# A change to a kernel

A Trainium2 kernel in raw Bass. Each change is traced through the code before it is run; then its result is given, and at the end why.

## The inputs

From the reference program:

~~~python
kernel_name = 'mk_seq_postln_d2_jaxref_r4_8a5948'
~~~

The reference program's inputs, by name, type and shape:

~~~text
L0_attn_x: float32 [4, 1024, 256]
L0_attn_Wq: float32 [256, 256]
L0_attn_Wk: float32 [256, 256]
L0_attn_Wv: float32 [256, 512]
L0_attn_Wg: float32 [256, 512]
L0_attn_Wgk1: float32 [256, 16]
L0_attn_Wgk2: float32 [16, 256]
L0_attn_bgk2: float32 [256]
L0_attn_Wo: float32 [512, 256]
L0_attn_rms_w: float32 [128]
L0_ffn_ln_gamma: float32 [256]
L0_ffn_ln_beta: float32 [256]
L0_ffn_router_w: float32 [8, 256]
L0_ffn_gate_up_w: float32 [8, 1536, 256]
L0_ffn_down_w: float32 [8, 256, 768]
L0_ffn_shared_gate_up_w: float32 [512, 256]
L0_ffn_shared_down_w: float32 [256, 256]
L1_attn_Wq: float32 [512, 256]
L1_attn_bq: float32 [512]
L1_attn_Wk: float32 [512, 256]
L1_attn_bk: float32 [512]
L1_attn_Wv: float32 [256, 256]
L1_attn_bv: float32 [256]
L1_attn_Wo: float32 [256, 256]
L1_attn_bo: float32 [256]
L1_attn_head_norm_w: float32 [16, 16]
L1_attn_lq1: float32 [16, 16]
L1_attn_lk1: float32 [16, 16]
L1_attn_lq2: float32 [16, 16]
L1_attn_lk2: float32 [16, 16]
L1_ffn_Wr: float32 [256, 8]
L1_ffn_Wi: float32 [8, 256, 256]
L1_ffn_Wo: float32 [8, 256, 256]
~~~

## The kernel

This version passes the check below. Parts that the changes do not touch are left out, as marked.

~~~python
from collections import namedtuple
from contextlib import ExitStack
import numpy as np
import concourse.bass as bass
from concourse import mybir
F32 = mybir.dt.float32
BF16 = mybir.dt.bfloat16
F32R = mybir.dt.float32r
I32 = mybir.dt.int32
U32 = mybir.dt.uint32
NT = 71
ALU = mybir.AluOpType
ACT = mybir.ActivationFunctionType
AX = mybir.AxisListType.X
# ... lines 15 to 59 left out
def gla(nc, A, K, PS, D, own):
    ctx = ExitStack()
    S = GLA(K.banks[0])
# ... lines 63 to 73 left out
    GAM, BET, RW = sb("GAM", [128, 256]), sb("BET", [128, 256]), sb("RW", [128, 2, 32])
    SEL = sb("SEL", [128, 16])
    TRI, MSK = sb("TRI", [128, 128]), sb("MSK", [128, 128], I32)
    XTS = [sb(f"XTS{i}", [128, 2, 4, 128]) for i in range(2)]
    XS = [sb(f"XS{i}", [128, 4, 256]) for i in range(2)]
    NTT = sb("NTT", [128, 2, 4, 128])
    XG = sb("XG", [128, 512])
    GA, GE, GG = sb("GA", [128, 1024]), sb("GE", [128, 1024]), sb("GG", [128, 1024])
    EP, EM = sb("EP", [128, 2, 512]), sb("EM", [128, 2, 512])
    QG = sb("QG", [128, 2, 512])
    KD, KG = sb("KD", [128, 2, 512]), sb("KG", [128, 2, 512])
    KZ = sb("KZ", [128, 4, 256])
    V = sb("V", [128, 4, 512])
    AT = sb("AT", [128, 16, 128])
    SG = sb("SG", [128, 4, 512])
    Y, YT = sb("Y", [128, 4, 512]), sb("YT", [128, 16, 128])
    ST8 = sb("S", [128, 2, 2, 4, 128])
    SQ = sb("SQ", [128, 128])
    WIN = [sb(f"WIN{i}", [128, 1536]) for i in HALF]
    WPH = [sb(f"WPH{i}", [128, 1536], F16) for i in HALF]
    WPL = [w[:].bitcast(F16)[:, 0:1536] for w in WIN]
    SS, SL, SR = sb("SS", [128, 16]), sb("SL", [128, 16]), sb("SR", [128, 16])
    raw = {n: (Y if n in "qv" else YT)[:].rearrange("p a b -> p (a b)")[:, c:c + 2 * w].rearrange("p (k w) -> p k w", k=2)
           for n, c, w in (("q", 0, 256), ("k", 0, 256), ("v", 1024, 512), ("g", 1024, 512))}
    squares = [GA[:, 0:512], GA[:, 512:1024], GE[:, 0:512], GE[:, 512:1024]]
    finished = {0: 1, 2: 2, 1: 3, 3: 4}
    xt_ld, xs_ld, xs_st = (S.g_xt0, S.g_xt1), (S.g_xs0, S.g_xs1), (S.g_st0, S.g_st1)
    piece_ld, piece_st = (S.g_ws0, S.g_ws1), (S.g_wst0, S.g_wst1)
    nth = lambda t: 16 * (t // 2 + 1)
    scale_of = lambda n: 2 * (n // 3) + n % 3 if n % 3 < 2 else 16 + n // 3
    ctx.close()
    turned = [list(range(8))]
    for t in range(8):
        turned.append([turned[-1][r] for r in (1, 2, 6, 3, 4, 5, 7, 0)])
    def out_banks(t):
        places = ((7, 0, 5, 6), (5, 6), (5, 6)) if t < 8 else ((3, 4, 6, 7), (3, 4), (6, 7))
        return (*([turned[t][i] for i in p] for p in places), turned[t][5 if t < 8 else 3])
    def logit_bank(u):
        return turned[u + 2][0] if u < 6 else out_banks(u + 1)[3]
    def sp(e, side):
        for d, n in ((K.EPS, "c_eps"), (K.IDN, "c_idn"), (K.IREV, "c_irev"), (W1, "wgk1")):
            e.dma_start(d[:], A[n]).then_inc(S.g_ld_first, 16)
        e.dma_start(XTS[0][:].rearrange("p k b s -> p (k b) s"), A["xt"][0]).then_inc(S.g_xt0, 16)
        e.dma_start(W2[:], A["wgk2"]).then_inc(S.g_ld_first, 16)
        for n in "qkvg":
            e.dma_start(raw[n], A[f"w{n}0"]).then_inc(S.g_ld_w, 16)
        for d, n in ((TRI, "c_tri"), (MSK, "c_msk"), (RMS, "rms"), (WO, "wo0")):
            e.dma_start(d[:], A[n]).then_inc(S.g_ld_tri, 16)
        e.dma_start(XTS[1][:].rearrange("p k b s -> p (k b) s"), A["xt"][1]).then_inc(S.g_xt1, 16)
        for t in HALF:
            e.dma_start(XS[t][:], x_in[:, :, t, :]).then_inc(xs_ld[t], 16)
        for d, n in ((GAM, "gam"), (BET, "bet"), (RW, "rw"), (SEL, "c_sel")):
            e.dma_start(d[:], A[n]).then_inc(S.g_ld_out, 16)
        def weights(n):
            if n > 1:
                e.wait_ge(piece_st[n % 2], 32 * (n // 2))
            j = 1536 * (n % 3)
            e.dma_start(WIN[n % 2][:], A["we"][n // 3][:, j:j + 1536]).then_inc(piece_ld[n % 2], 16)
        def pairs(n):
            j = n % 3
            e.wait_ge(S.wplo, n + 1)
            for d, o in ((WPH, (0, 1536, 6144)[j]), (WPL, (3072, 4608, 7680)[j])):
                e.dma_start(D.WP[n // 3][:, o:o + 1536], d[n % 2][:, 0:1536]).then_inc(piece_st[n % 2], 16)
        weights(0)
        weights(1)
        e.wait_ge(S.g_ld_out, 64)
        for d, n in ((D.XR[0:128, :], 256), (D.XN[0:128, 0:256], 256), (D.XN[0:128, 256:260], 4)):
            e.dma_start(d, GAM[:, 0:n]).then_inc(S.g_nst, 16)
        for t in range(9):
            if t == 8:
                side.ahead_experts(e)
            if t > 0:
                pairs(3 * t - 1)
            if t < 6:
                e.wait_ge(S.xlo, t + 1)
                e.wait_ge(S.pe_x1, t + 1)
                e.dma_start(XTS[t % 2][:].rearrange("p k b s -> p (k b) s"), A["xt"][t + 2]).then_inc(xt_ld[t % 2], 16)
            if t < 8:
# ... lines 152 to 159 stand in the diff
                u = t - 1
                e.wait_ge(S.mv, 2 * u + 2)
                e.dma_start(x_out[:, :, u, :], XS[u % 2][:]).then_inc(xs_st[u % 2], 16)
            if t < 7:
                weights(3 * t + 3)
            if t > 0:
                if u + 2 < 8:
                    e.wait_ge(xs_st[u % 2], nth(u))
                    e.wait_ge(S.nr, u + 1)
                    e.dma_start(XS[u % 2][:], x_in[:, :, u + 2, :]).then_inc(xs_ld[u % 2], 16)
                e.wait_ge(S.nr, u + 1)
                e.dma_start(xn_out[:, :, u, :], nav[:, :, u, :]).then_inc(S.g_nst, 16)
    def pool(e):
        for d, z in ((AT, 0.0), (ST8, 0.0)):
            e.memset(d[:], z).then_inc(S.g_cleared, 1)
        for t in range(9):
            u = t - 1
            if t < 8:
                for h in HALF:
                    lastc = EP[:, h, :].rearrange("p (c s) -> p c s", s=64)[:, :, 63:64].to_broadcast([128, 8, 64])
                    e.wait_ge(S.kd, 2 * t + h + 1)
                    e.wait_ge(S.ep, 2 * t + h + 1)
                    if t > 0:
                        e.wait_ge(S.pe_kz, 2 * t)
                    e.tensor_tensor(KG[:, h, :].rearrange("p (c s) -> p c s", s=64), KD[:, h, :].rearrange("p (c s) -> p c s", s=64),
                                    lastc, ALU.mult).then_inc(S.kg, 1)
                if t == 0:
                    e.wait_ge(S.g_ld_tri, 64)
                    e.tensor_scalar(WO[:], WO[:], RMS[:, 0:1], None, ALU.mult).then_inc(S.wor, 1)
    def act(e, side):
        def explog():
            e.preload_act_table_set("natural_log_exp_and_others")
        def high(n):
            c, w, p = scale_of(n), WIN[n % 2], WPH[n % 2]
            e.wait_ge(piece_ld[n % 2], 16 * (n // 2 + 1))
            if n > 1:
                e.wait_ge(piece_st[n % 2], 32 * (n // 2))
            k = own.act.on(e.activation(p[:], w[:], ACT.Square, accum_out=K.WSS[:, c:c + 1]))
            e.wait_ge(own.act.sem, k)
            k = own.act.on(e.activation(K.WSC[:, c:c + 1], K.WSS[:, c:c + 1], ACT.Ln, bias=K.EPS[:, 3:4], scale=2.0 ** -30))
            e.wait_ge(own.act.sem, k)
            k = own.act.on(e.activation(K.WSC[:, c:c + 1], K.WSC[:, c:c + 1], ACT.Exp, scale=-0.5))
            e.wait_ge(own.act.sem, k)
            e.activation(p[:], w[:], ACT.Copy, scale=K.WSC[:, c:c + 1]).then_inc(S.wphi, 1)
        def turned_logits(u):
            e.wait_ge(S.pe_x1, u + 3)
            e.wait_ge(S.pe_lg, u)
            e.activation(XG[:, 256:512], PS[:, logit_bank(u), 256:512], ACT.Copy).then_inc(S.xg, 1)
        def gate_rows(t):
            e.wait_ge(S.pe_x1, t + 1)
            if t > 0:
                e.wait_ge(S.pe_g2, 2 * t)
            n = 512 if t > 1 else 256
            e.activation(XG[:, 0:n], PS[:, turned[t][0], 0:n], ACT.Identity, bias=K.EPS[:, 4:5], scale=1.0).then_inc(S.xg, 1)
        def roots(t, p):
            c = slice(8 * p, 8 * p + 8)
            e.wait_ge(S.sm, 4 * t + 2 * p + 2)
            rsqrt(e, own.act, K, SR[:, c], SS[:, c], SL[:, c], 1.0 / 128, 0).then_inc(S.sr, 1)
        for t in range(9):
            u = t - 1
            bank = turned[t]
            yt_bank = out_banks(t)[0]
            if t == 0:
                e.wait_ge(S.g_xt0, 16)
                e.activation(XTH[:], XTS[0][:], ACT.Copy).then_inc(S.xhi, 1)
                e.wait_ge(S.g_ld_w, 64)
                for n in "qkvg":
                    e.activation(WH[n][0][:], raw[n], ACT.Copy).then_inc(S.whi, 1)
            if t < 8:
                if t == 0:
                    gate_rows(0)
                explog()
                for p in HALF:
                    kb, c = bank[5 + p], slice(512 * p, 512 * p + 512)
                    e.wait_ge(S.pe_g2, 2 * t + p + 1)
# ... lines 235 to 293 left out
                rsqrt(e, own.act, K, K.RS[:, 0:4], K.MV[:, 0:4, 1], K.LV[:, 0:4], 1.0, 0).then_inc(S.rs, 1)
            if t < 8:
                if t < 7:
                    e.wait_ge(xt_ld[(t + 1) % 2], nth(t + 1))
                    e.wait_ge(S.pe_g, 4 * t + 4)
                    e.activation(XTH[:], XTS[(t + 1) % 2][:], ACT.Copy).then_inc(S.xhi, 1)
            if t == 8:
                side.silu(e, 1, 0)
                side.silu(e, 1, 1)
                turned_logits(7)
            if t < 8:
                high(3 * t + 2)
                if t == 0:
                    e.wait_ge(S.g_ld_out, 64)
                    for i, d in enumerate((GAM, BET)):
                        n = own.act.on(e.activation(GE[:, 256 * i:256 * i + 256], d[:], ACT.Square, accum_out=K.GBN[:, i:i + 1]))
                    e.wait_ge(own.act.sem, n)
                if t > 0:
                    for k in HALF:
                        e.wait_ge(S.pe_nt, 2 * u + k + 1)
                        if u > 0:
                            e.wait_ge(S.pe_x1, u + 2)
                        e.activation(NTT[:, k], rows(PS[:, out_banks(t)[2][k], :]), ACT.Copy).then_inc(S.ntt, 1)
                for b in QUAD:
                    e.wait_ge(S.pe_o, 8 * t + 4 + finished[b])
                    e.wait_ge(S.gg, 2 * t + 2)
                    if t == 7 and b == 3:
                        e.wait_ge(S.sm, 4 * t + 1)
                    e.activation(squares[0] if t == 7 and b == 3 else squares[b], PS[:, bank[(3, 4, 7, 0)[b]], :], ACT.Square).then_inc(S.sq, 1)
                    if b == 2:
                        roots(t, 0)
                if t == 7:
                    side.turned_x(e, 0)
                else:
                    gate_rows(t + 1)
                roots(t, 1)
    def dve(e, side):
        def low(n):
            c, w, h, l = scale_of(n), WIN[n % 2], WPH[n % 2], WPL[n % 2]
            e.wait_ge(S.wphi, n + 1)
            e.scalar_tensor_tensor(out=l, in0=w[:], scalar=K.WSC[:, c:c + 1], in1=h[:], op0=ALU.mult, op1=ALU.subtract).then_inc(S.wplo, 1)
        for t in range(9):
            u = t - 1
            bank = turned[t]
            _, wo_bank, nt_bank, lg_bank = out_banks(t)
            xu = [XS[u % 2][:, b, :] for b in QUAD]
            if t == 0:
                e.wait_ge(S.xhi, 1)
                e.tensor_tensor(XTL[:], XTS[0][:], XTH[:].bitcast(F32), ALU.subtract).then_inc(S.xlo, 1)
                for i, n in enumerate("qkvg"):
                    e.wait_ge(S.whi, i + 1)
                    e.tensor_tensor(WH[n][1][:], raw[n], WH[n][0][:].bitcast(F32), ALU.subtract).then_inc(S.wlo, 1)
            if t < 8:
                for p in HALF:
                    c = slice(512 * p, 512 * p + 512)
                    e.wait_ge(S.ga, 2 * t + p + 1)
                    if t > 0:
                        e.wait_ge(S.pe_tri, 2 * t)
                    e.scalar_tensor_tensor(out=GG[:, c], in0=PS[:, bank[5 + p], :], scalar=0.0, in1=GA[:, c],
                                           op0=ALU.min, op1=ALU.subtract).then_inc(S.gg, 1)
                for h in HALF:
                    e.wait_ge(S.ep, 2 * t + h + 1)
                    e.wait_ge(S.pe_qk, 4 * t + h + 1)
                    if t > 0:
                        e.wait_ge(S.pe_o, 8 * t)
                    e.scalar_tensor_tensor(out=QG[:, h, :], in0=PS[:, bank[1 + h], :], scalar=0.125, in1=EP[:, h, :],
                                           op0=ALU.mult, op1=ALU.mult).then_inc(S.qg, 1)
                    e.wait_ge(S.em, 2 * t + h + 1)
                    e.wait_ge(S.pe_qk, 4 * t + 2 + h + 1)
                    if t > 0:
                        e.wait_ge(S.pe_at, 4 * t)
                        e.wait_ge(S.kg, 2 * t)
                    e.tensor_tensor(KD[:, h, :], PS[:, bank[3 + h], :], EM[:, h, :], ALU.mult).then_inc(S.kd, 1)
            for p in HALF:
                if t > 0:
                    e.wait_ge(S.pe_wo, 2 * u + p + 1)
# ... lines 370 to 377 stand in the diff
            if t == 8:
                side.gate_up(e, 0, 1)
            if t < 8:
                for h in HALF:
                    for hh in HALF:
                        i = 2 * h + hh
                        e.wait_ge(S.pe_at, 4 * t + i + 1)
                        if t == 0:
                            e.wait_ge(S.g_cleared, 1)
                            e.wait_ge(S.g_ld_tri, 64)
                        else:
                            e.wait_ge(S.pe_ob, t)
                        for p in HALF:
# ... lines 391 to 402 stand in the diff
                e.wait_ge(S.rs, 2 * u + 2)
                if u == 0:
                    e.wait_ge(S.g_ld_out, 64)
                for b in QUAD:
                    n = own.dve.on(e.scalar_tensor_tensor(out=nav[:, b, u, :], in0=xu[b], scalar=K.MV[:, b, 0:1], in1=GAM[:], op0=ALU.subtract, op1=ALU.mult))
                for b in QUAD:
                    e.wait_ge(own.dve.sem, n - 3 + b)
                    a = e.scalar_tensor_tensor(out=nav[:, b, u, :], in0=nav[:, b, u, :], scalar=K.RS[:, b:b + 1], in1=BET[:], op0=ALU.mult, op1=ALU.add)
                a.then_inc(S.nr, 1)
            def bring_logits(u):
                e.wait_ge(S.pe_lg, u + 1)
                e.tensor_copy(lgv[:, :, u, :].rearrange("p (h j) e -> p h j e", h=2),
                              PS[:, logit_bank(u), 0:32].rearrange("p (j h e) -> p h j e", j=2, h=2)).then_inc(S.lg, 1)
            def gated(b):
                for hd in QUAD:
                    c = slice(128 * hd, 128 * hd + 128)
                    e.wait_ge(S.sr, 2 * t + b // 2 + 1)
                    e.wait_ge(S.sga, 4 * t + b + 1)
                    if t > 0:
                        e.wait_ge(S.pe_yt, 4 * t)
                    a = e.scalar_tensor_tensor(out=Y[:, b, c], in0=PS[:, bank[(3, 4, 7, 0)[b]], c],
                                               scalar=SR[:, 4 * b + hd:4 * b + hd + 1], in1=SG[:, b, c], op0=ALU.mult, op1=ALU.mult)
                a.then_inc(S.yy, 1)
            def turn_out():
                for k in HALF:
                    e.wait_ge(S.pe_nt, 2 * u + k + 1)
                    e.wait_ge(S.pe_lg, u)
                    e.tensor_copy(NTT[:, k], rows(PS[:, nt_bank[k], :])).then_inc(S.ntt, 1)
            if t < 8:
                for c in HALF:
                    for h in HALF:
                        for b in QUAD:
                            i = 16 * t + 8 * c + 4 * h + b
                            ecol = EP[:, h, 128 * b + 64 * c + 63:128 * b + 64 * c + 64]
                            e.wait_ge(S.pe_sk, 2 * t + h + 1)
                            if c == 1:
                                e.wait_ge(S.pe_o, 8 * t + 4)
                            if i >= 8:
                                e.wait_ge(S.ss, i - 7)
                            else:
                                e.wait_ge(S.g_cleared, 2)
                            e.scalar_tensor_tensor(out=ST8[:, 1 - c, h, b, :], in0=ST8[:, c, h, b, :], scalar=ecol,
                                                   in1=PS[:, bank[(5, 1)[c] + h], 128 * b:128 * b + 128], op0=ALU.mult, op1=ALU.add).then_inc(S.ss, 1)
                if t < 7:
                    e.wait_ge(S.xhi, t + 2)
                    e.tensor_tensor(XTL[:], XTS[(t + 1) % 2][:], XTH[:].bitcast(F32), ALU.subtract).then_inc(S.xlo, 1)
                for b in QUAD:
                    src = squares[0] if t == 7 and b == 3 else squares[b]
                    e.wait_ge(S.sq, 4 * t + b + 1)
                    if t > 0:
                        e.wait_ge(S.sr, 2 * t - 1 + b // 2)
                    e.tensor_reduce(SS[:, 4 * b:4 * b + 4], src.rearrange("p (h v) -> p h v", h=4), AX, ALU.add).then_inc(S.sm, 1)
                    if b == 2:
                        gated(0)
                        gated(1)
                gated(2)
                gated(3)
                if t > 0:
                    bring_logits(u)
                if t < 7:
                    low(3 * t + 2)
            else:
                side.gate_up(e, 1, 0)
                side.gate_up(e, 1, 1)
                turn_out()
            if t == 8:
                bring_logits(7)
            if t == 7:
                side.gate_up(e, 0, 0)
                low(23)
    def pe(e, side):
        idn = K.IDN
        def project(o, n, b, k, start, stop):
            return mm3(e, o, XTH[:, k, b, :], XTL[:, k, b, :], WH[n][0][:, k, :], WH[n][1][:, k, :], start, stop)
        def strips(o, w, x):
# ... lines 478 to 492 left out
        for t in range(9):
# ... lines 494 to 581 left out
            if t < 8:
                for h in HALF:
                    e.wait_ge(S.qg, 2 * t + 2)
                    e.wait_ge(S.kd, 2 * t + 2)
                    for b in QUAD:
                        c = slice(128 * b, 128 * b + 128)
                        for hh in HALF:
                            r = slice(64 * hh, 64 * hh + 64)
                            a = e.matmul(PS[:, bank[1 + 2 * h + hh], c], KD[r, h, c], QG[r, h, c], start=True, stop=True)
# ... lines 591 to 630 left out
            if t < 8:
                for h in HALF:
                    e.wait_ge(S.kz, 2 * t + 2)
                    e.wait_ge(S.sga, 4 * t + h + 3)
                    for b in QUAD:
                        for c in HALF:
                            r = slice(64 * c, 64 * c + 64)
                            for hh in HALF:
                                hd = 2 * h + hh
                                a = e.matmul(PS[64 * hh:64 * hh + 64, bank[(5, 1)[c] + h], 128 * b:128 * b + 128],
                                             KZ[r, b, 64 * hd:64 * hd + 64], V[r, b, 128 * hd:128 * hd + 128], start=True, stop=True)
                    a.then_inc(S.pe_sk, 1)
                for c in HALF:
                    if c == 1 and t > 0:
                        turn_out()
                    for f in HALF:
                        if f:
                            e.wait_ge(S.pe_of, 2 * (2 * t + c + 1))
                        for n in QUAD:
# ... lines 650 to 654 left out
                            for b, hh in ((j, f), (2 + j, 1 - f)):
                                hd, r = 2 * h + hh, slice(64 * hh, 64 * hh + 64)
# ... lines 657 to 685 left out
class Vector:
# ... lines 687 to 697 left out
    def red(self, o, x, op):
        self.wait()
        return self.put(self.e.tensor_reduce(o, x, AX, op))
# ... lines 701 to 723 left out
def turned_weights(sb):
    parts = [[sb(f"WW{n}{i}", [128, 2, 512], F32R) for i in HALF] for n in "HL"]
    tables = [sb(f"CS{i}", [128, 2, 1024], F32) for i in HALF]
    return namedtuple("Turned", "high low raw squares tables")(
        parts[0], parts[1], [tables[0][:, :, 512 * i:512 * i + 512] for i in HALF], [tables[1][:, :, 512 * i:512 * i + 512] for i in HALF], tables)
LARGEST = 2.0 ** 13
MOE = group("""m_ld_cnt m_ld_shared m_ld_we m_ld_first m_xr0 m_xr1 m_st0 m_st1 m_one m_gex
    pe_snt pe_sup pe_sdn pe_cnt pe_xt pe_up pe_ht pe_dn
    snt ssu shs sxa lgs probs chosen gap gexp te gex rev gat hot pe_ss qs qr xsc xih wgt hots pe_idx idx xit si hh scl hs ht htl yo
    ww_ld ww_sq ww_ab ww_hi ww_lo pe_ww ww_mx ww_rt ww_cq cs_ld ww_cs""")
def moe(nc, A, K, PS, D, own, before):
    ctx = ExitStack()
    S = MOE(K.banks[1])
# ... lines 737 to 761 left out
    MW, MB, RW, BD, CQ = (sb(n, [128, 2]) for n in ("MW", "MB", "RTW", "BD", "CQ"))
# ... lines 763 to 853 left out
    def pool(e):
# ... lines 855 to 870 left out
        for s in range(NT + 6):
            if s < NT:
# ... lines 873 to 891 left out
    def act(e):
# ... lines 893 to 919 left out
        def high(s):
            e.wait_ge(S.pe_xt, s + 1)
            e.wait_ge(S.xsc, 3)
            if s > 1:
                e.wait_ge(S.pe_up, s - 1)
# ... lines 925 to 927 left out
        def prepare(s):
# ... lines 929 to 931 left out
            if s in (6, 7):
                e.wait_ge(S.ww_mx, 1)
# ... lines 934 to 936 left out
            if s == 12:
                e.wait_ge(S.ww_mx, 3)
                n = own.act.on(e.activation(RW[:], MW[:], ACT.Ln, scale=256.0))
                e.wait_ge(own.act.sem, n)
                e.activation(RW[:], RW[:], ACT.Exp, scale=0.5).then_inc(S.ww_rt, 1)
            if 15 <= s < 19:
# ... lines 943 to 945 left out
                e.wait_ge(S.pe_ww, 2)
# ... lines 947 to 957 left out
        for s in range(NT + 1):
            if s + 1 < NT:
                high(s + 1)
            if s < NT:
                gu = PS[:, 3 * (s % 2):3 * (s % 2) + 3, :].rearrange("p k s -> p (k s)")
                e.wait_ge(S.pe_up, s + 1)
                if s > 0:
                    e.wait_ge(S.hh, s)
# ... lines 966 to 968 left out
            if s < NT:
# ... lines 970 to 985 left out
    def dve(e):
# ... lines 987 to 1008 left out
        e.tensor_reduce(QNS[:, 2:3], PS[:, 7, 0:16], AX, ALU.add).then_inc(S.qs, 1)
# ... lines 1010 to 1052 left out
        def places(k):
# ... lines 1054 to 1075 left out
        def scales():
# ... lines 1077 to 1079 left out
            v.wait()
            v.put(e.scalar_tensor_tensor(out=UN[:], in0=UN[:], scalar=2.0 ** -30, in1=QNS[:, 2:3], op0=ALU.mult, op1=ALU.mult))
            v.put(e.tensor_scalar(IFD[:], QNS[:, 3:4], 2.0 ** -30, None, ALU.mult))
            v.put(e.reciprocal(POSR[:, 0:24], K.WSC[:]))
            v.wait()
            v.put(e.reciprocal(GSC[:], UN[:]))
            v.wait()
            v.put(e.tensor_scalar(ISC, ISC, GSC[:, 0:1], None, ALU.mult))
            for k in HALF:
                v.tt(CT, TE[:].unsqueeze(2).to_broadcast([128, 72, 8]), CNT[:, 233:241].unsqueeze(1).to_broadcast([128, 72, 8]), ALU.is_equal)
                v.tt(CT, CT, ISC.rearrange("p (x k) -> p k x", k=2)[:, k].unsqueeze(1).to_broadcast([128, 72, 8]), ALU.mult)
                v.wait()
                e.tensor_reduce(XSC[:, k, :], CT, AX, ALU.add).then_inc(S.xsc, 1)
                e.wait_ge(S.xsc, k + 1)
            v.tt(CT, TE[:].unsqueeze(2).to_broadcast([128, 72, 8]), CNT[:, 233:241].unsqueeze(1).to_broadcast([128, 72, 8]), ALU.is_equal)
            v.tt(CT, CT, ISD.unsqueeze(1).to_broadcast([128, 72, 8]), ALU.mult)
            v.wait()
            e.tensor_reduce(HSC[:], CT, AX, ALU.add).then_inc(S.xsc, 1)
            e.wait_ge(S.xsc, 3)
        hidden(3)
        tiles(0)
        added(3)
        places(0)
        hidden(4)
        added(4)
        tiles(1)
        places(1)
        hidden(5)
        number(1)
        added(5)
        index()
        experts()
        hidden(6)
        scales()
        added(6)
        hidden(7)
        added(7)
        def turned(s):
            e.wait_ge(S.xih, s + 1)
            if s > 1:
                e.wait_ge(S.pe_up, s - 1)
            for k in HALF:
                a = e.scalar_tensor_tensor(out=XIL[s % 2][:, k, :], in0=PS[:, 6 + s % 2, 128 * k:128 * k + 128], scalar=XSC[:, k, s:s + 1],
                                           in1=XIH[s % 2][:, k, :], op0=ALU.mult, op1=ALU.subtract)
            a.then_inc(S.xit, 1)
        def gate(s):
            x = XI[(s + 2) % 3]
            e.wait_ge(K.gathered[(s + 2) % 3], 16 * (s // 3 + 1))
            if s == 0:
                e.wait_ge(S.rev, 1)
            else:
                e.wait_ge(S.gat, s)
            n = own.dve.on(e.scalar_tensor_tensor(out=G2[:], in0=x[:, 256:260:2], scalar=REV[:, s:s + 1], in1=x[:, 257:260:2], op0=ALU.is_equal, op1=ALU.mult))
            e.wait_ge(own.dve.sem, n)
            if s > 2:
                e.wait_ge(S.yo, s - 2)
            e.tensor_reduce(GAT[:, s % 3:s % 3 + 1], G2[:], AX, ALU.add).then_inc(S.gat, 1)
        def turned_low(s):
            b = 3 * (s % 2)
            if s > 1:
                e.wait_ge(S.pe_dn, s - 1)
            for k, n in enumerate((512, 256)):
                c = slice(512 * k, 512 * k + n)
                e.wait_ge(S.ht, 2 * s + k + 1)
                e.scalar_tensor_tensor(out=HTL[s % 2][:, c], in0=PS[:, b + k, 0:n], scalar=HSC[:, s:s + 1], in1=HTH[s % 2][:, c],
                                       op0=ALU.mult, op1=ALU.subtract).then_inc(S.htl, 1)
        def row_scale(s):
            r = RC[:, s % 3:s % 3 + 1]
            e.wait_ge(S.hh, s + 1)
            n = own.dve.on(e.tensor_reduce(HMX[:], HI, AX, ALU.max, apply_absolute_value=True))
            e.wait_ge(own.dve.sem, n)
            if s > 2:
                e.wait_ge(S.yo, s - 2)
            n = own.dve.on(e.tensor_scalar(r, HMX[:], IFD[:, 0:1], 1e-30, ALU.mult, ALU.max))
            e.wait_ge(own.dve.sem, n)
# ... lines 1155 to 1167 stand in the diff
                e.tensor_tensor(W.low[s - 10][:], W.raw[s - 10], W.high[s - 10][:].bitcast(F32), ALU.subtract).then_inc(S.ww_lo, 1)
            if s == 13:
                e.wait_ge(S.ww_rt, 1)
                v.n = own.dve.on(e.scalar_tensor_tensor(out=BD[:], in0=RW[:], scalar=1e-15, in1=MB[:], op0=ALU.add, op1=ALU.add))
                v.wait()
                v.put(e.reciprocal(CQ[:], BD[:]))
                v.put(e.scalar_tensor_tensor(out=K.SCL[:], in0=BD[:, 0:1], scalar=0.25 * 2.0 / LARGEST / LARGEST, in1=BD[:, 1:2], op0=ALU.mult, op1=ALU.mult))
                v.wait()
                e.tensor_scalar(CQ[:], CQ[:], LARGEST / 2.0 ** 0.5, None, ALU.mult).then_inc(S.ww_cq, 1)
        turned(0)
# ... lines 1178 to 1183 stand in the diff
                if s > 0:
                    e.wait_ge(S.pe_ht, s)
                else:
                    e.wait_ge(S.m_st1, nth(7))
                e.scalar_tensor_tensor(out=HI, in0=gu[:, 768:1536], scalar=UN[:, 0:1], in1=SI[:], op0=ALU.mult, op1=ALU.mult).then_inc(S.hh, 1)
            if 0 < s <= NT:
                turned_low(s - 1)
            if s < NT:
                row_scale(s)
            if s > 1:
                d = s - 2
                e.wait_ge(S.pe_dn, d + 1)
                e.wait_ge(S.gat, d + 1)
                if d > 1:
                    e.wait_ge(y_st[d % 2], nth(d - 2))
                e.tensor_scalar(YI[d % 2][:], PS[:, 3 * ((d + 1) % 2) + 2, 0:256], GAT[:, d % 3:d % 3 + 1], RC[:, d % 3:d % 3 + 1],
                                ALU.mult, ALU.mult).then_inc(S.yo, 1)
            if s < NT:
                gate(s)
            prepare(s)
    def turn_x(e, t):
        for k in HALF:
            if t == 0:
                e.wait_ge(G.ss, 128)
            elif t < AHEAD:
                e.wait_ge((S.ssu, S.shs)[k], 2 * t - 1)
            elif t == AHEAD:
                e.wait_ge(S.sxa, 2 * t)
            else:
                e.wait_ge(S.snt, 2 * t - 1 + k)
            for b in QUAD:
                a = e.transpose(PS[:, turn_bank(t)[k], 128 * b:128 * b + 128], nav[:, b, t, 128 * k:128 * k + 128], K.IDN[:])
            a.then_inc(S.pe_snt, 1)
    def shared_up(e, t, f, o):
        c = 256 * o + 128 * f
        e.wait_ge(S.snt, 2 * t + 2)
        if t == 0:
            e.wait_ge(S.m_ld_shared, 32)
            if f == 0:
                e.wait_ge((G.ntt, G.lg)[o], (14, 7)[o])
        elif t < AHEAD:
            if f == 0:
                e.wait_ge(S.sxa, 2 * t - 1 + o)
        else:
            e.wait_ge((S.ssu, S.shs)[o], 2 * t - f)
            if f == 0:
                e.wait_ge(S.sxa, 2 * t - 1 + o)
        for k in HALF:
            a = e.matmul(PS[:, up_bank(t, f)[o], :], SGU[:, k, c:c + 128], SNT[:, k, :], start=k == 0, stop=k == 1)
        a.then_inc(S.pe_sup, 1)
    def shared_down(e, t):
        e.wait_ge(S.shs, 2 * t + 2)
        for p in HALF:
            for j in HALF:
                b = 2 * p + j
                for f in HALF:
                    a = e.matmul(PS[:, down_bank(t)[p], 256 * j:256 * j + 256], SHS[:, f, 128 * b:128 * b + 128], SDN[:, f, :], start=f == 0, stop=f == 1)
            a.then_inc(S.pe_sdn, 1)
    def pe(e):
        leave(e, K, before)
        idn = K.IDN
        high = lambda r, off, n: W16[:, bass.ds(r + off, n)]
        def up_rows(o, s, r, c):
            e.wait_ge(S.xit, s + 1)
            for k in HALF:
                a = mm3(e, o, XIH[s % 2][:, k, :], XIL[s % 2][:, k, :], high(r, 1536 * k + 512 * c, 512), high(r, 3072 + 1536 * k + 512 * c, 512), k == 0, k == 1)
            return a
        def turn(t):
            turn_x(e, t)
        def up(t):
            for f in (1, 0):
                for o in HALF:
                    shared_up(e, t, f, o)
        def down(t):
            shared_down(e, t)
        def number_rows():
            e.wait_ge(S.hots, 2)
            for i in range(64):
                k, t = i // 32, i % 32
                e.wait_ge(S.hot, 2 * k + 2)
                a = e.matmul(PS[:, 7, 0:144].rearrange("p (q s) -> p q s", q=2), ROW[k][:, t, :], TIL[k][:, :, t, :], start=i == 0, stop=i == 63)
            a.then_inc(S.pe_idx, 1)
        e.wait_ge(S.m_one, 1)
        e.matmul(PS[:, 7, 0:24], ONE[:], K.WSS[:], start=True, stop=True).then_inc(S.pe_ss, 1)
        turn(AHEAD)
        up(AHEAD)
        turn(AHEAD + 1)
        e.wait_ge(S.chosen, 1)
        e.wait_ge(S.m_ld_cnt, 32)
        e.matmul(PS[:, 6, 0:256], SLT[:], SI[:, 0:256], start=True, stop=True)
        e.wait_ge(S.m_one, 1)
        e.matmul(PS[:, 6, 256:512], ONE[:], SI[:, 0:256], start=True, stop=True).then_inc(S.pe_cnt, 1)
        down(AHEAD)
        up(AHEAD + 1)
        for t in range(AHEAD + 1, 8):
            if t < 7:
                turn(t + 1)
            down(t)
            if t < 7:
                up(t + 1)
            if t == 4:
                number_rows()
        def turn_rows(s):
            e.wait_ge(K.gathered[(s + 2) % 3], 16 * (s // 3 + 1))
            if s > 1:
                e.wait_ge(S.xit, s - 1)
            if s in (10, 11):
                e.wait_ge(S.ww_mx, s - 8)
            for k in HALF:
                a = e.transpose(PS[:, 6 + s % 2, 128 * k:128 * k + 128], XI[(s + 2) % 3][:, 128 * k:128 * k + 128], idn[:])
            a.then_inc(S.pe_xt, 1)
        def row_lengths(i, s):
            e.wait_ge(S.ww_sq, i + 1)
            for k in HALF:
                a = e.matmul(PS[:, 6 + s % 2, :], ONE[:], W.squares[i][:, k, :], start=k == 0, stop=k == 1)
            a.then_inc(S.pe_ww, 1)
        def down_rows(s, r):
            b, h, l = 3 * ((s + 1) % 2) + 2, HTH[s % 2], HTL[s % 2]
            if s == 0:
                e.wait_ge(S.m_ld_first, 16)
            if s + 2 >= NT:
                e.wait_ge(S.yo, s - 1)
            o = PS[:, b, 0:256]
            for i in range(6):
                if i in (0, 4):
                    e.wait_ge(S.ht, 2 * s + 1 + i // 4)
                for part in HALF:
                    e.matmul(o, h[:, 128 * i:128 * i + 128], high(r, 6144 + 1536 * part + 256 * i, 256), start=i + part == 0, stop=False)
            for i in range(6):
                if i in (0, 4):
                    e.wait_ge(S.htl, 2 * s + 1 + i // 4)
                a = e.matmul(o, l[:, 128 * i:128 * i + 128], high(r, 6144 + 256 * i, 256), start=False, stop=i == 5)
            a.then_inc(S.pe_dn, 1)
        turn_rows(0)
        e.wait_ge(S.sxa, 16)
        e.wait_ge(S.te, 1)
        e.wait_ge(S.m_ld_we, 144)
        places = {}
        for s in range(NT + 2):
            b0, b1 = 3 * (s % 2), 3 * ((s + 1) % 2)
            if s < NT:
                r = e.value_load(TI[0:1, s:s + 1], min_val=0, max_val=7 * 9216)
                places[s] = r
                for c in HALF:
# ... lines 1328 to 1347 stand in the diff
        e.wait_ge(S.yo, NT)
        e.wait_ge(S.ww_cs, 4)
        e.wait_ge(y_st[0], nth(NT - 1))
        e.wait_ge(y_st[1], nth(NT - 2))
    side = dict(ahead_loads=ahead_loads, ahead_experts=ahead_experts, turned_x=turned_x, silu=silu, gate_up=gate_up, add_shared=add_shared,
                turn_x=turn_x, shared_up=shared_up, shared_down=shared_down)
    return namedtuple("Stage", "pe dve act pool sp done side")(pe, dve, act, pool, sp, done, namedtuple("Side", side)(**side))
ROPE = group("""r_ld_mrc r_mrc r_ld_v r_x0 r_x1 r_x2 r_x3 r_x4 r_x5 r_x6 r_x7 r_vs0 r_vs1 r_pp0 r_pp1 r_pp2
    r_vhi r_vlo r_mv r_rs r_nm r_xn pe_rx r_xhi r_xlo pe_ab tt r_sum r_hi r_lo pe_val r_val r_ones""")
BEFORE_K = 9
F16 = mybir.dt.float16
def feed(n):
    if n < 6:
        g, i = 0, n
    else:
        g, i = (n - 6) // 7 + 1, (n - 6) % 7
        if g == 8:
            return "turn", 7, 0
        if i == 2:
            return "turn", g - 1, 0
        i -= i > 2
    return ("moments", g, i) if i < 4 else (("root", "norm")[i - 4], g, 0)
def rope(nc, A, K, PS, D, own, before):
    ctx = ExitStack()
    S = ROPE(K.banks[0])
    sb = lambda n, s, d=F32: ctx.enter_context(nc.sbuf_tensor(n, s, d))
    X = K.X
    XH, XO = sb("XH", [128, 2, 4096], F32R), sb("XO", [128, 2, 4096], F32R)
    NMR = sb("NMR", [128, 4])
    W = K.W
    WWH, WWL, CS = W.high, W.low, W.tables
    WV1, BV = sb("WV1", [128, 2, 256]), sb("BV", [128, 256])
    WVH, WVL = sb("WVH", [128, 2, 256], F32R), sb("WVL", [128, 2, 256], F32R)
    VS = [sb(f"VS{i}", [128, 4, 288]) for i in range(2)]
    BB = sb("BB", [128, 2, 4])
    NP = 3
    TT = [sb(f"TT{i}", [128, 4, 512]) for i in range(NP)]
    PP = [sb(f"PP{i}", [128, 2, 2, 512], F16) for i in range(NP)]
    x_in = D.XR[128:4224, :].rearrange("(p t) d -> p t d", p=128)
    x_ld, vs_st, pp_st = (S.r_x0, S.r_x1, S.r_x2, S.r_x3, S.r_x4, S.r_x5, S.r_x6, S.r_x7), (S.r_vs0, S.r_vs1), (S.r_pp0, S.r_pp1, S.r_pp2)
    nth = lambda t: 16 * (t // 2 + 1)
    place = lambda i: (i // 8, i // 2 % 2, i % 2, i // 4 % 2)
    ahead = lambda i: [n for n in (BEFORE_K + 2 * i, BEFORE_K + 2 * i + 1) if n < 56]
    ctx.close()
    def sp(e, fetch_first):
        leave(e, K, before)
        def residual(g):
            e.dma_start(X[:, 4 * g:4 * g + 4, :], x_in[:, 4 * g:4 * g + 4, :]).then_inc(x_ld[g], 16)
        residual(0)
        for d, n in ((BB, "bqk"), (WV1, "wv1"), (BV, "bv")):
            e.dma_start(d[:], A[n]).then_inc(S.r_ld_v, 16)
        for g in range(1, 8):
            residual(g)
        e.dma_start(K.MRF[:], A["c_mrc"]).then_inc(S.r_ld_mrc, 16)
        def store(i):
            b, qi, c, hf = place(i)
            e.wait_ge(S.r_lo, i + 1)
            e.dma_start(D.PARTS[qi, b, c, :, :, 512 * hf:512 * hf + 512].rearrange("f p s -> p f s"),
                        PP[i % NP][:].rearrange("p a h s -> p (a h) s")).then_inc(pp_st[i % NP], 16)
        for i in range(32):
            if i > 0:
                store(i - 1)
            if i in (12, 14, 16):
                if i == 12:
                    e.wait_ge(K.cleared, 2)
                    for z, n in enumerate((3, 3, 2)):
                        e.wait_ge(pp_st[z], 16 * n)
                fetch_first(e, (i - 12) // 2)
            if i % 4 == 3:
                b, q = i // 8, i // 4 % 2
                e.wait_ge(S.r_val, i // 2 + 1)
                e.dma_start(D.VP[b][:, 4 * q:4 * q + 4, :], VS[q][:]).then_inc(vs_st[q], 16)
        store(31)
    def pool(e):
        leave(e, K, before)
        clear(e, K, K.banks[1], 2)
# ... lines 1424 to 1463 left out
    def dve(e):
# ... lines 1465 to 1488 left out
        def low(i):
            e.wait_ge(S.r_hi, i + 1)
            e.tensor_tensor(PP[i % NP][:, 1, :, :], TT[i % NP][:, 0:2, :], PP[i % NP][:, 0, :, :], ALU.subtract).then_inc(S.r_lo, 1)
# ... lines 1492 to 1497 left out
        for i in range(32):
# ... lines 1499 to 1509 left out
            if i > 0:
                low(i - 1)
# ... lines 1512 to 1525 left out
        low(31)
# ... lines 1527 to 1590 left out
def attention(nc, A, K, PS, D, own, before, keep):
    S = ATT(K.banks[1])
    s4 = lambda n, s, d=F32: keep.enter_context(nc.sbuf_tensor(n, s, d))
    X = K.X
# ... lines 1595 to 1620 left out
    places, later = [K.MR[:, 128 * h:128 * h + 128] for h in HALF], K.MR[:, 256:320]
# ... lines 1622 to 1684 left out
        bank = singles[len(single_turns) % 3]
        single_turns[key] = (bank, single_freed.get(bank))
        single_freed[bank] = (sem, value)
    def turn(key, sem, value, bank=None):
# ... lines 1689 to 1919 left out
    def means(e):
        e.wait_ge(S.sq1, 32)
        e.tensor_reduce(MS[:], OB[:].rearrange("p i (h d) -> p (i h) d", d=16), AX, ALU.add).then_inc(S.ms, 1)
# ... lines 1923 to 1930 left out
    def dve(e):
        e.wait_ge(K.cleared, 2)
        def differences():
# ... lines 1934 to 1937 left out
            e.tensor_reduce(L1[:], LQ[:, 0, :].rearrange("p (h d) -> p h d", d=16), AX, ALU.add).then_inc(S.lam1, 1)
            e.wait_ge(S.lam2, 1)
            e.tensor_reduce(L2[:], LQ[:, 2, :].rearrange("p (h d) -> p h d", d=16), AX, ALU.add).then_inc(S.lam2, 1)
# ... lines 1941 to 1947 left out
        def maximum(v, u):
# ... lines 1949 to 1962 left out
            e.tensor_reduce(dst, src, AX, ALU.max).then_inc(S.mx, 1)
# ... lines 1964 to 1974 left out
        def means_of(b, c):
            e.wait_ge(S.sq1, 8 * b + 2 * c + 2)
            e.tensor_reduce(MS[:, 32 * c:32 * c + 32], OB[:, 2 * c:2 * c + 2, :].rearrange("p i (h d) -> p (i h) d", d=16), AX, ALU.add).then_inc(S.ms, 1)
# ... lines 1978 to 2047 left out
    def pe(e):
# ... lines 2049 to 2073 left out
        def maximum(v, u):
# ... lines 2075 to 2083 left out
            if masked:
                for h in HALF:
                    for x in HALF:
                        r = slice(64 * x, 64 * x + 64)
                        c = n - 128 + 64 * h
                        e.matmul(PS[:, kb + x, 0:n * len(parts)].rearrange("p (z s) -> p z s", s=n)[:, :, c:c + 64], places[h][r, :],
# ... lines 2090 to 2178 left out
def mix(nc, A, K, PS, D, own, out, at, keep):
    S, T = at.M, at.S
    X, OA, CH, CL = K.X, at.OA, at.CH, at.CL
# ... lines 2182 to 2199 left out
    use = lambda n, k: 2 * n + k
# ... lines 2201 to 2275 left out
    def dve(e):
        v = Vector(e, own.dve)
        def low(n):
            c = slice(512 * n, 512 * n + 512)
            e.wait_ge(S.zhi, n + 1)
            e.tensor_tensor(ZL[:, :, c], XF[n % 2], ZH[:, :, c].bitcast(F32), ALU.subtract).then_inc(S.zlo, 1)
# ... lines 2282 to 2332 left out
        low(0)
        at.denominators(e, 31)
        for n in range(1, 6):
            if n == 3:
                differences(0)
            low(n)
# ... lines 2339 to 2421 left out
def program(nc, A, out):
    with ExitStack() as ctx:
        PS = ctx.enter_context(nc.psum_tensor("PS", [128, 8, 512], F32))
# ... lines 2425 to 2428 left out
        small.update(NALL=sb("NALL", [128, 32, 256], F32, room))
        room.close()
        small.update(W=turned_weights(lambda n, s, d: sb(n, s, d, room)))
        room.close()
        small.update(E=sb("E", [128, 4, 4, 512], F32, room))
        room.close()
        small.update(ZH=sb("ZH", [128, 2, 4096], F32R))
        small.update(LGA=sb("LGA", [128, 32, 8], F32, first), X=None, QK=None, MRF=None, MR=None,
                     WSS=sb("WSS", [128, 24], F32, first), WSC=sb("WSC", [128, 24], F32, first), GBN=sb("GBN", [128, 2], F32, first),
                     banks=[[ctx.enter_context(nc.semaphore(f"s{i}_{j}")) for j in range(n)] for i, n in enumerate((64, 60, 22))],
                     left=ctx.enter_context(nc.semaphore("left")), cleared=ctx.enter_context(nc.semaphore("cleared")),
                     gathered=[ctx.enter_context(nc.semaphore(f"gathered{i}")) for i in range(3)], added=[ctx.enter_context(nc.semaphore(f"added{i}")) for i in range(2)])
# ... lines 2441 to 2450 left out
        K = K._replace(X=sb("X", [128, 32, 256]), QK=sb("QK", [128, 6, 2, 1024], F16), MRF=sb("MRF", [128, 320]),
                       MR=sb("MR", [128, 320], BF16))
# ... lines 2453 to 2556 left out
~~~

## The check

Each version is built for the chip and then run in the instruction-level simulator with its race detector on. The run must end, and the outputs must be finite and agree with the reference within bounds. A version can fail by a data race, a semaphore race, a deadlock, NaN or inf, wrong values, a read of memory that it has not written, or a refusal by the build. The simulator fills memory that was never written with NaN and refuses most reads of bytes that still belong to an earlier tile. The race detector takes semaphore waits and drains, with what follows from them, as order. Queue order serves between TensorE's matmuls and transposes, except in the row-tile case below; on another engine it does not order a compute instruction's write after an earlier compute instruction's read, whatever the distance. It also counts as data races, when nothing orders them, two engines on one PSUM bank and 32-partition quadrant, reads included; two matmuls from different row tiles of one tiling mode into one bank and quadrant; and two Pool instructions in which different Q7 cores both read or both write the same 16 partitions, the cores being counted from each operand's start partition. A wait on an engine's compute instruction covers its earlier compute instructions. Most reads of SBUF or PSUM bytes last written under another tensor's name are refused, padding included.

## Change 1, to the kernel above

~~~diff
--- before.py
+++ after.py
@@ -152,8 +152,8 @@
                 if t > 0:
                     weights(3 * t + 1)
                 pairs(3 * t)
+                weights(3 * t + 2)
                 pairs(3 * t + 1)
-                weights(3 * t + 2)
             if t == 7:
                 side.ahead_loads(e)
             if t > 0:
@@ -370,8 +370,8 @@
                     e.wait_ge(xs_ld[u % 2], nth(u))
                     e.tensor_tensor(XS[u % 2][:, 2 * p:2 * p + 2, :], XS[u % 2][:, 2 * p:2 * p + 2, :],
                                     PS[:, wo_bank[p], :].rearrange("p (b d) -> p b d", b=2), ALU.add).then_inc(S.xa, 1)
-                if t < 8:
-                    low(3 * t + p)
+                if p == 0 and 0 < t < 8:
+                    low(3 * t)
             if t > 0:
                 e.wait_ge(S.xa, 2 * u + 2)
                 layernorm_stats(e, own.dve, K.ST, K.MV, xu).then_inc(S.mv, 1)
@@ -391,12 +391,16 @@
                             a = e.copy_predicated(AT[:].rearrange("p (b g) s -> p b g s", b=4)[:, 2 * p:2 * p + 2, i, :], MSK[:].unsqueeze(1).to_broadcast([128, 2, 128]),
                                                   PS[:, bank[1 + i], 256 * p:256 * p + 256].rearrange("p (b s) -> p b s", b=2))
                         a.then_inc(S.at, 1)
+            if t == 0:
+                low(0)
             if t > 0:
                 e.wait_ge(S.rs, 2 * u + 1)
                 for a in layernorm_apply(e, K, xu, xu):
                     n = own.dve.on(a)
                 e.wait_ge(own.dve.sem, n)
                 layernorm_stats(e, own.dve, K.ST, K.MV, xu).then_inc(S.mv, 1)
+            if t < 8:
+                low(3 * t + 1)
             if t == 8:
                 side.add_shared(e, 0)
             if t > 0:
@@ -1155,13 +1159,13 @@
             if s > 0:
                 e.wait_ge(S.hs, s)
             e.reciprocal(SCL[:], r).then_inc(S.scl, 1)
+        def lengths(s):
+            e.wait_ge(S.pe_ww, s - 7)
+            e.tensor_reduce(MW[:, s - 8:s - 7], PS[:, 6 + s % 2, :], AX, ALU.max).then_inc(S.ww_mx, 1)
         def prepare(s):
             if s == 5:
                 e.wait_ge(S.ww_ab, 1)
                 e.tensor_reduce(MB[:], BQK, AX, ALU.max).then_inc(S.ww_mx, 1)
-            if s in (8, 9):
-                e.wait_ge(S.pe_ww, s - 7)
-                e.tensor_reduce(MW[:, s - 8:s - 7], PS[:, 6 + s % 2, :], AX, ALU.max).then_inc(S.ww_mx, 1)
             if s in (10, 11):
                 e.wait_ge(S.ww_hi, s - 9)
                 e.wait_ge(S.ww_mx, 1)
@@ -1178,6 +1182,8 @@
         for s in range(NT + 2):
             if s + 1 < NT:
                 turned(s + 1)
+            if s in (8, 9):
+                lengths(s)
             if s < NT:
                 gu = PS[:, 3 * (s % 2):3 * (s % 2) + 3, :].rearrange("p k s -> p (k s)")
                 e.wait_ge(S.si, s + 1)
@@ -1328,20 +1334,24 @@
                     if s > 1:
                         e.wait_ge(S.htl, 2 * (s - 2) + 1 + c)
                     up_rows(PS[:, b0 + c, :], s, r, c)
+                if s == 0:
+                    up_rows(PS[:, 2, :], 0, r, 2).then_inc(S.pe_up, 1)
             if s + 1 < NT:
                 turn_rows(s + 1)
-            if s < NT:
+            if s in (8, 9):
+                row_lengths(s - 8, s)
+            if 0 < s < NT:
                 if s > 2:
                     e.wait_ge(S.yo, s - 2)
                 up_rows(PS[:, b0 + 2, :], s, r, 2).then_inc(S.pe_up, 1)
-            if s in (8, 9):
-                row_lengths(s - 8, s)
+            if s == NT:
+                down_rows(s - 2, places[s - 2])
             if 0 < s <= NT:
                 e.wait_ge(S.hs, s)
                 for i in range(6):
                     a = e.transpose(PS[:, b1 + i // 4, 128 * (i % 4):128 * (i % 4) + 128], HI[:, 128 * i:128 * i + 128], idn[:])
                 a.then_inc(S.pe_ht, 1)
-            if s > 1:
+            if s > 1 and s != NT:
                 down_rows(s - 2, places[s - 2])
     def done(e):
         e.wait_ge(K.cleared, 1)
~~~

### Trace

1. Hunks in order.
- a: the `sp` loop issues `weights(3t+2)` between `pairs(3t)` and `pairs(3t+1)` (WIN, piece_ld, piece_st, wplo).
- b: the stage-one `dve` loop keeps `low(3t)` at p == 0 only for 0 < t < 8.
- c: `low(0)` moves after the copy_predicated block, and `low(3t+1)` after the second layernorm_stats.
- d: `lengths(s)` leaves `prepare` (MW, PS bank 6+s%2, pe_ww, ww_mx).
- e: `lengths(8)` and `lengths(9)` now follow `turned(s+1)`.
- f: in the moe `pe` loop, the third `up_rows` at s == 0 precedes `turn_rows(1)`. `row_lengths` precedes the third `up_rows`. At s == NT, `down_rows(69)` precedes the `hs` wait and the transposes.

2. Hunk a: can the load overwrite WIN that is still in use? `weights(n)` waits `piece_st[n % 2]` at `32 * (n // 2)`.
- t=0: weights(2) waits piece_st[0] ≥ 32. That is both stores of pairs(0), issued just before it.
- t=3: weights(11) waits piece_st[1] ≥ 160. Odd pieces 1, 3, 5, 7, 9 give 5·32 = 160, all issued.
- t=7: weights(23) waits piece_st[1] ≥ 352. Odd pieces 1 to 21 give 11·32 = 352.
The stores wait `S.wplo, n + 1`, and `low` waits `wphi`, so both engine reads of WIN end first. By the Trainium skill's page on DMA, the full count means that the data has landed. No partial count is used.

3. Hunks b and c: does each low run once and in order? t=0 gives low(0), low(1), low(2). t=4 gives 12, 13, 14. t=7 gives 21, 22, 23. wplo reaches 24, and the `wplo, n + 1` waits keep their meaning.

Could the delay form a cycle? Act's high(3t+2) needs weights(3t+2), which needs pairs(3t), which needs low(3t). Hunk a takes pairs(3t+1) out of that chain. For t > 0, low(3t+1) follows layernorm_apply, which waits rs 2u+1. The passing order had low(3t+1) before the mv increment that this root needs, so high(3t+1) does not sit behind that root. The last rs instruction printed on act comes before high(3t+2). XS for u was loaded two sp iterations earlier. At t=0, low(0) waits only for wphi 1, and the copy_predicated block needs pe_at, tri and cleared. No cycle shows in the printed lines. Act lines 235 to 293 and PE lines 494 to 581 are left out, so any order that PE took indirectly from the older position of low cannot be read.

4. Does WPH[n % 2] stay safe with low(3t+1) later? high(3t+3) waits `piece_st` for pair 3t+1, which is stored only after its wplo. Closed by `e.wait_ge(piece_st[n % 2], 32 * (n // 2))`.

5. Hunks d and e: s=8. PE passes xit 9 inside up_rows c=0, so both readers of bank 6 have finished (`turned` waits xih). It then issues turn_rows(9) into bank 7 and row_lengths(0) into bank 6, which raises pe_ww to 1. DVE runs turned(9), then `wait_ge(S.pe_ww, 1)`, then reads bank 6, raising ww_mx from 1 to 2.

The next writer of bank 6 is turn_rows(10) at PE s=9, which waits `ww_mx, s - 8` = 2. At s=9, lengths(9) reads bank 7 and raises ww_mx to 3, and turn_rows(11) waits 3. The counts hold.

6. Is there a cycle around pe_ww? DVE stalls at lengths(8) before hh 9. PE needs htl 13 and 14 (turned_low(6), DVE s=7) and xit 9 (DVE s=7) before row_lengths(0). Neither lies behind lengths(8). At s=9, row_lengths(1) needs `ww_sq` 2. The line that increments it is left out, though act's branch `if s in (6, 7)` precedes that trip. turned(10) needs turn_rows(10), which needs only ww_mx 2. No cycle is found.

7. Hunk f, s=0: bank 2 receives its first up_rows before turn_rows(1). The same TensorE queue has already passed xit 1, `sxa, 16` and the shs wait of shared_down, so the earlier readers are covered. turn_rows(1) uses bank 7, which is disjoint.

8. Hunk f, s=NT=71: `down_rows(69)` has `b = 3*((69+1) % 2) + 2` = 2. Who last used bank 2? At PE s=70, b0 = 0 and `up_rows(PS[:, b0 + 2, :], ...)` writes bank 2 as the last third of gu(70). DVE at s=70 has `gu = PS[:, 0:3, :]` and reads it with `in0=gu[:, 768:1536]`, which is the second half of bank 1 and all of bank 2. That read is signalled by hh = 71.

Does PE wait for it? In the old order `e.wait_ge(S.hs, s)` with s=71 stood in front. It marks the end of work on HI of row group 70, after hh 71. In the new order PE passes these waits before the first matmul of down_rows(69):
- `yo, s - 1` = 68, raised at DVE s=69 with d=67;
- `ht, 2*69+1` = 139.
The htl wait comes only after the twelve high matmuls. The PE waits left from s=70 reach hs 70, which concerns gu(69) in banks 3 to 5.

9. Could ht 139 imply hh 71? ht is produced on act, and its lines are left out. The printed DVE order bounds it: hh(70), then turned_low(69) waiting ht 139 and 140, then row_scale(70), which raises scl to 71. row_scale waits `hs, s` before rewriting SCL, so hs uses SCL, and hs 71 needs scl 71. Hence ht(69) must precede hs(70) on act, or DVE would never reach row_scale(70). So ht 139 cannot inherit the hh wait that goes with hs(70).

Act's printed wait on `hh` in that iteration is `e.wait_ge(S.hh, s)` = 70, which is the older product. The input of ht is the transposes of group 69 in banks 3 and 4 (pe_ht 70), which do not require hh 71. A separate hh 71 wait in an unseen line would have no data need behind it.

10. What follows on the machine? Act finishes si(70). DVE then begins the 768-column read while act begins ht(69) on its first 512 columns. PE is released by ht 139 and writes bank 2, columns 0:256, with start=True. DVE may still be reading bank 2 on all quadrants. The Trainium skill's page on PSUM says that a TensorE write and a VectorE read on one bank and quadrant collide, so the hardware does not arbitrate. The columns overlap as well, so the gate-up product of group 70 is itself exposed.

11. Does the exchanged order hurt elsewhere at s=71? The transposes of group 70 write banks 0 and 1 after hs 71. Then s=72 runs down_rows(70) into bank 5, since 3*(71%2)+2 = 5, with `yo` 69 waited. That trip keeps its order. No cycle appears: down_rows(69) needs ht 140 and htl 140 from iteration 70, neither of which needs s=71.

12. Weighing: hunks a to e and the s=0 part close on their semaphores. The fault expected first is the PE write of bank 2 by down_rows(69), unordered with DVE's read of gu(70), because the wait on hs 71 now comes after it. The race detector should report this whatever the timing. The remaining doubt is an unseen hh wait in front of ht on act.

Verdict before the run: it fails with a data race (chance of passing: 7 in 100).

### Result

The version failed with a data race.

~~~text
PsumBankConflict: PSUM bank conflict (core 0): PE WRITE(PS) and the earlier DVE READ(PS) both use PSUM bank 2, partitions 0-31, and nothing orders them: the earlier instruction is DVE instruction #1574 and engine PE is only synchronized with DVE instructions through #1571.
Prior Instruction I-13174 : DVE TensorScalarPtr wait:S[s1_16]>=70 out=[dt.float32@HB_set:[[1536, 128], [1, 768]]] in=[dt.float32@PS_set+768:[[4096, 128], [1, 768]], dt.float32@UN_set:[[1, 128], [1, 1]], dt.float32@SI_set:[[768, 128], [1, 768]]] op0=AluOpType.mult reverse0=False op1=AluOpType.mult reverse1=False apply_transpose=False is_tensor_scalar_addr=False is_scalar_tensor_tensor=True is_tensor_tensor_scan=False negate_second_output=False  update:S[s1_43]++1
Current Instruction I-34151 :  PE Matmult out=[dt.float32@PS_set+1024:[[4096, 128], [1, 256]]] in=[dt.float16@WALL_set:R[PE_tmp_34149][[73728, 128], [1, 256]], dt.float16@CW_set:[[2048, 128], [1, 128]]] start_tensor_calc=True stop_tensor_calc=False tile_size=(128, 128) tile_position=(0, 0) 
~~~

## Trying a fix

Steps 8 to 10 found it: the PE matmult is the first of down_rows(69) into bank 2. DVE #1574, waiting pe_ht 70 and raising hh to 71, reads gu(70); PE is synchronized only through #1571. The moved call needs its own hh 71 wait.

~~~diff
--- before.py
+++ after.py
@@ -1346,4 +1346,5 @@
                 up_rows(PS[:, b0 + 2, :], s, r, 2).then_inc(S.pe_up, 1)
             if s == NT:
+                e.wait_ge(S.hh, s)
                 down_rows(s - 2, places[s - 2])
             if 0 < s <= NT:
~~~

At s = 71 the wait covers the read of gu(70) before bank 2 is written, and keeps down_rows(69) ahead of the last transposes. The read needs pe_ht 70 and, through si 71, likely pe_up 71, both issued by PE at s = 70, so no cycle arises. hh ends at 71, so no later increment can disturb the count. The tail after this matmul could still hide a fault; its transposes keep hs 71 and its last down_rows keeps yo 69. Chance of passing: 93 in 100.

The patched version passed the check.

The run confirms that the patched version builds, ends and passes in the simulator; it was not run on a chip. The patch cures the fault with one wait for exactly the missing product. It gives up only the overlap of `down_rows(69)` with that read, and keeps the call ahead of the `hs` wait. Act's `e.wait_ge(S.pe_up, s + 1)`, which is 71 at s = 70, is printed; that `si` 71 is raised behind it is inferred, because the line that raises `si` is left out. No run tested a hunk alone.

## Why change 1 failed

The deciding rule is in the check's text and on the Trainium skill's PSUM page: two engines on one bank and quadrant must be ordered. By that page a TensorE write and a VectorE read of one bank and quadrant collide on a chip if they meet in time, and the read can return wrong data. Before the change, `e.wait_ge(S.hs, s)` with s=71 stood in front of `down_rows(69)` and carried the end of the product. The line that raises `hs` is left out, so this is inferred from the passing version and the printed waits. Chip: not run.

The trace in hindsight. The forecast before the run was right, by the right cause. Steps 8 and 9 decided it: bank 2, `hh` 71 unwaited, `ht` 139 unable to imply it.

Step 6 is false in "which needs only ww_mx 2": `turn_rows(10)` also waits `K.gathered[0]` ≥ 64 and `xit` ≥ 9. The finding does not depend on it. Step 3 is false for u = 0 and 1 in "XS for u was loaded two sp iterations earlier": those two loads are issued before the `sp` loop. This changes nothing either, since no wait of `sp` stands in front of those two loads.

Step 9 rested on left-out act lines for how `hs` uses `SCL`. The message does not show how `hs` uses `SCL`, but it settles the conclusion that `ht` 139 does not carry `hh` 71, since the waits that PE had passed did not order it after the read. The patched version, which keeps the other hunks, settles in the simulator the doubts of steps 3 and 6 about left-out lines and `ww_sq`.

To carry over. When a matmul group is hoisted above a wait, list the earlier accesses to its PSUM bank and quadrants by every other engine, and check that the remaining waits, directly or through what they imply, order each of them before the first matmul. A loop's last iterations need their own check, because waits that the steady iterations pass may be absent there.
